# A change to a kernel

A Trainium2 kernel in raw Bass. Each change is traced through the code before it is run; then its result is given, and at the end why.

## The inputs

From the reference program:

~~~python
kernel_name = 'mk_flamingo_gated_d2_seqx_r8_b286d2'
~~~

The reference program's inputs, by name, type and shape:

~~~text
x: float32 [4, 256, 128]
ctx_512: float32 [4, 512, 64]
g_xattn: float32 [2]
g_ffn: float32 [2]
L0_xattn_Wk: float32 [128, 128]
L0_xattn_bk: float32 [128]
L0_xattn_Wq: float32 [128, 128]
L0_xattn_bq: float32 [128]
L0_xattn_Wv: float32 [128, 128]
L0_xattn_bv: float32 [128]
L0_xattn_Wck: float32 [64, 128]
L0_xattn_bck: float32 [128]
L0_xattn_Wcq: float32 [128, 128]
L0_xattn_bcq: float32 [128]
L0_xattn_Wcv: float32 [64, 128]
L0_xattn_bcv: float32 [128]
L0_xattn_Wp: float32 [128, 128]
L0_xattn_bp: float32 [128]
L0_ffn_gate_w: float32 [8, 128]
L0_ffn_wi_gate: float32 [8, 512, 128]
L0_ffn_wi_up: float32 [8, 512, 128]
L0_ffn_wo: float32 [8, 128, 512]
L1_xattn_Wq: float32 [128, 128]
L1_xattn_bq: float32 [128]
L1_xattn_Wk: float32 [64, 128]
L1_xattn_bk: float32 [128]
L1_xattn_Wv: float32 [64, 128]
L1_xattn_bv: float32 [128]
L1_ffn_Wg: float32 [8, 128]
L1_ffn_bg: float32 [8]
L1_ffn_w1: float32 [8, 256, 128]
L1_ffn_w2: float32 [8, 128, 128]
~~~

## The kernel

This version passes the check below. Parts that the changes do not touch are left out, as marked.

~~~python
import math
from contextlib import ExitStack
import concourse.bass as bass
from concourse import mybir
F32 = mybir.dt.float32
BF16 = mybir.dt.bfloat16
U32 = mybir.dt.uint32
ALU = mybir.AluOpType
ACT = mybir.ActivationFunctionType
AX = mybir.AxisListType
P = 128
BANK = 512
# ... lines 13 to 18 left out
def flamingo_gated_kernel(nc, a, out):
    B, S, D = a["x"].shape
# ... lines 21 to 24 left out
    NT = B * S // P
    QT = S // P
    NC = B * SC // P
    CT = SC // P
    TOK = B * S
    E = a["L0_ffn_gate_w"].shape[0]
    NF0 = a["L0_ffn_wi_gate"].shape[1] // P
    NF1 = a["L1_ffn_w1"].shape[1] // 2 // P
    CAPACITY = max(int(TOK / E * CAPACITY_FACTOR), 1)
    assert D == P and QT == 2 and CT == 4 and NF1 == 1 and NF0 == 4 and E == 8 and HD == 8
# ... lines 35 to 39 left out
    KW = S + SC
# ... lines 41 to 48 left out
    with ctx:
# ... lines 50 to 83 left out
        ones_b = sb("ones_b", [P, KW], BF16)
        iota_e = sb("iota_e", [P, E])
        half_neg = sb("half_neg", [P, NT])
        table = sb("table", [P, 1])
# ... lines 88 to 98 left out
        parts = sb("parts", [P, B, 3, XW], BF16)
        qcat = sb("qcat", [P, B, PAIR, QW], BF16)
        kcat = sb("kcat", [P, B, PAIR, KW], BF16)
        zeros = sb("zeros", [P, ZW])
        v_aug = sb("v_aug", [P, NT + NC, H, HA])
        N_P_PARTS = P_BATCHES * 3 * XW // (2 * BANK)
        N_P_MORE = NPT - 2 * (2 * XW // BANK) - N_P_PARTS
        p_more = sb("p_more", [P, N_P_MORE * BANK])
        p_slots = [x.rearrange("p (s n) -> p s n", n=BANK)[:, i, :]
                   for x, m in ((qk[:, :, :].rearrange("p s n -> p (s n)"), 2 * XW // BANK),
                                (qk_r[:, :, :].rearrange("p s n -> p (s n)"), 2 * XW // BANK),
                                (p_more[:, :], N_P_MORE),
                                (parts[:, 0:P_BATCHES].rearrange("p b c n -> p (b c n)")[:, 0:N_P_PARTS * 2 * BANK]
                                 .bitcast(F32), N_P_PARTS)) for i in range(m)]
        ot_sb = sb("ot_sb", [P, BANK])
# ... lines 114 to 137 left out
        EW = 3 * NF0 * P
        N_SPARE = 2
        assert KW * PAIR // 2 == 2 * EW
        SLOTS = 2 * CAPACITY
        NST = 3
        ST_ROWS = (P, P, SLOTS - 2 * P)
        assert 0 < ST_ROWS[2] <= P and SLOTS % 64 == 0
        HALF = D // 2
        assert ST_ROWS[2] == HALF
        ZROWS = E * SLOTS
# ... lines 148 to 156 left out
        rank_off = sb("rank_off", [P, NST])
# ... lines 158 to 166 left out
        raw = [raw_f(e).rearrange("p (m n d) -> p m n d", m=3, n=NF0) for e in range(E)]
        w_t = [w_t_f(e).rearrange("p (m f) -> p m f", m=3) for e in range(E)]
        hh = q_place(0, 2 * NF0 * SLOTS).rearrange("p (s f k) -> p s f k", s=2, f=NF0)
        hh1 = q_place(0, 2 * BANK).rearrange("p (s k) -> p s k", s=2)
        xs_t = p_more[:, 0:2 * SLOTS].rearrange("p (s k) -> p s k", s=2)
        AFTER_HH = 2 * NF0 * SLOTS
# ... lines 173 to 176 left out
        sg = qk_r[:, :, SC:SC + BANK]
        acc = k_place(3, 0, NT * D).rearrange("p (t d) -> p t d", t=NT)
        v1 = q_place(AFTER_HH + 6 * D + NC * P, NC * D).rearrange("p (t d) -> p t d", t=NC)
        q1_t = qk[:, :, SC:SC + BANK]
        def q1_of(first, end):
            return q1_t[:, first // (BANK // P), first % (BANK // P) * P:first % (BANK // P) * P + (end - first) * P]
# ... lines 183 to 189 left out
        psum = ctx.enter_context(nc.psum_tensor("psum", [P, 8 * BANK], F32))
        def bank(i, n=1):
            return psum[:, i * BANK:(i + n) * BANK]
# ... lines 193 to 201 left out
        pad_in = [sem(f"pad_in{n}") for n in range(B)]
        perm_in = sem("perm_in")
        tanh_in = sem("tanh_in")
        stats_in = [sem(f"stats_in{i}") for i in range(4)]
        rstd_in = [sem(f"rstd_in{i}") for i in range(4)]
# ... lines 207 to 215 left out
        cat_in = [sem(f"cat_in{n}") for n in range(B)]
# ... lines 217 to 219 left out
        mrow_in = [sem(f"mrow_in{n}") for n in range(2 * B)]
# ... lines 221 to 252 left out
        got_in = [[sem(f"got_in{s}{k}") for k in range(2)] for s in range(3)]
# ... lines 254 to 257 left out
        wt_in = [sem(f"wt_in{i}") for i in range(2)]
        gu_full = [sem(f"gu_full{i}") for i in range(2)]
        sg_in = [sem(f"sg_in{i}") for i in range(2)]
        hh_in = [sem(f"hh_in{i}") for i in range(2)]
        dn_full = [sem(f"dn_full{i}") for i in range(2)]
        dn_taken = [sem(f"dn_taken{i}") for i in range(2)]
        kv1_full = sem("kv1_full")
        kv1_act = sem("kv1_act")
# ... lines 266 to 284 left out
        assert NC // 4 == B
        jobs = [(kind, 0) for kind in ("ct", "ck", "xt", "bias", "q", "k")]
        for b in range(1, B):
            jobs += [(kind, b) for kind in ("xt", "ct", "q", "k", "ck")]
        N_FIRST = len(jobs) - 5
        for b in range(B):
# ... lines 291 to 295 left out
        def job_at(kind, index):
            return jobs.index((kind, index))
# ... lines 298 to 301 left out
        NPART = 2 * B
# ... lines 303 to 310 left out
            return late[:1] + cross[:PP] + early + cross[PP:] + late[1:]
        TURN_LAG = 2
        N1 = len(units_of(0))
        pass1 = []
        for n in range(NPART):
            u = units_of(n)
            if n:
                u.insert(TURN_LAG, ("turn", n - 1))
            pass1 += u
        turn_at = {u[1]: i for i, u in enumerate(pass1) if u[0] == "turn"}
        turn_at[NPART - 1] = len(pass1)
        split_after = {b: max(i for i, u in enumerate(pass1) if u[0] != "turn" and u[1] == b)
                       for b in range(NPART)}
        LEAD = N1 + 7
        def pass1_before(step):
            return min(len(pass1), LEAD + -(-step * (N1 + 1) // (3 * PP)))
        NHEAD = B * H
        def q_cols(kind):
            return kind * S
        def k_cols(kind):
            return kind * S
        NHT = TOK // BANK
        TPH = BANK // P
        EARLY = 3 * QT
        EARLY_AT = dict(rows=81, project=83, turn=89, router=91, count=94)
        BACK = ((0, 2), (2, 4), (4, 8))
        ROWS_AT, QUERIES_AT = 1, 2
        def groups_of(i):
            return {0: ((0, 2), (2, 4), (4, 8)), 1: ((0, EARLY), (EARLY, 8)), 2: BACK}.get(i, ((0, 4), (4, 8)))
        def expert_weights(e):
            return [a["L0_ffn_wi_gate"][e].rearrange("(n f) d -> f n d", f=P),
                    a["L0_ffn_wi_up"][e].rearrange("(n f) d -> f n d", f=P),
                    a["L0_ffn_wo"][e].rearrange("d (n f) -> d n f", f=P)]
        block = ctx.enter_context(nc.Block())
        O_BANK = 7
        TAKE_AT = 9
        N_ZERO = 2
        FAR = 1.0e6
        N_CONSTS = 14
        DOWN_AFTER = 1
        KV1_BANK = [2, 3, 4, 5] * 2
        N_IN_LATE = 10
        N_IN_WCK, N_IN_WQ, N_IN_W = 2, 6, 7
        UNITS1 = [(s, e) for s in range(NHT) for e in range(E)]
        CHOOSE_AFTER, WEIGH_AFTER = 2, 3
        HALF_AFTER, ROUTER_AFTER = 1, 2
        DN_BANK = [6, 7, 1, 0]
        W_BANK = [2, 4, 5, 6]
# ... lines 359 to 365 stand in the diff
            return bank(GU_BANK[i % 3] + m)[:, 0:SLOTS]
        def down_bank(e, t):
            return bank(LAST_DOWN[t] if e == E - 1 else 6)
        WEIGH_AT = 16
        def taken_after(i):
            return 0 if i < WEIGH_AFTER else min(i, 2 * (i - WEIGH_AFTER) + 1)
        LG_BANK = [(1, 3), (0,)]
        LAST_UNIT = NHT * E - 1
        LAST_PIECES = 2
        PIECE, TPP = BANK // LAST_PIECES, TPH // LAST_PIECES
        COUNT_BANK = [0, 7]
        GW_AT = 2 * P
        RSTD_AFTER, RSTD_PUT = 3 * H + 2 * QUAD - 1, 7
        def every(cat, b, r):
            return cat[r:P:GROUP, b]
        def lay_out_q(b):
            for r in range(NPROD):
                yield every(qcat, b, r), parts[:, b, Q_PART[r], 0:QW]
        def lay_out_k(b, first, end):
            for r in range(NPROD):
                yield every(kcat, b, r)[:, :, first:end], parts[:, b, K_PART[r], QW + first:QW + end]
        SPLIT_DVE = 2
        SPLIT_POOL = 1
        def wait_laid(eng, b):
            eng.wait_ge(cat_in[b], 16 * 2 * NPROD)
            if b == 0:
                eng.wait_ge(self_in, 16 * NPROD)
        NG = NHEAD // QUAD
        STEPS = 3 * QUAD // 2
        TURN_AT, TURN_TAIL = 4, 1
        ROUNDS_AT = ((0,), (1, 2), (3,), (4,), (5,), ())
        TAIL = NG - 5
        assert pass1_before(STEPS * (TAIL + 2)) == len(pass1)
        TURN_BANK = 3
        LAST_TURN = STEPS * (TAIL + 2) + 1
        O_BANKS = (O_BANK, 2)
        def o_bank(n):
            return O_BANKS[max(n - TAIL, 0) % 2]
        s2_place, ot_place = {}, {}
        for step in range(STEPS * (NG + 1)):
            if step < STEPS * NG:
                for par in range(PAR):
                    s2_place[2 * step + par] = len(s2_place) + len(ot_place)
            if step % STEPS == TURN_AT and 2 * STEPS <= step < (TAIL + 2) * STEPS:
                ot_place[step // STEPS - 2] = len(s2_place) + len(ot_place)
        def s2_bank(place):
            return bank(S2_BANK + place % S2_RING)
        def unit_of(head, part):
            return 6 * (head // 2) + 2 * part + head % 2
        @block.sync
        def _(sp):
# ... lines 417 to 423 left out
            def pad(b):
                for r in (M_ROW, M_ROW + 1):
                    sp.dma_start(every(kcat, b, r), ones_b[:, :]).then_inc(pad_in[b], 16)
# ... lines 427 to 495 left out
            for e in range(E):
                first = e * SLOTS
                sp.dma_start(xs[:, e, 0:2, :], rows_in[first:first + 2 * P, :].rearrange("(p t) d -> p t d", t=2))\
                    .then_inc(xs_in[e], 16)
                sp.dma_start(xs[0:ST_ROWS[2], e, 2, :], rows_in[first + 2 * P:first + SLOTS, :]).then_inc(xs_in[e], 16)
# ... lines 501 to 508 left out
            for s, (first, end) in enumerate(BACK):
                for k in range(2):
                    sp.dma_start(got[:, k, first:end, :], back[k, :, first:end, :]).then_inc(got_in[s][k], 16)
            out_v = out.rearrange("b (t p) d -> p (b t) d", p=P)
            done_tiles = [(0, TPH)] + [(TPH + c * TPP, TPH + (c + 1) * TPP) for c in range(LAST_PIECES)]
            for n, (first, end) in enumerate(done_tiles):
                sp.wait_ge(dn_taken[1], E if n == 0 else LAST_UNIT + n)
# ... lines 516 to 518 left out
        def _(pool):
# ... lines 520 to 528 left out
            const(pool.memset(half_neg[:, :], -0.5))
            const(pool.memset(c_t[DC:DC + 1, 0:SC], 1.0))
            pool.memset(ones_b[:, :], 1.0).then_inc(zero_in, 1)
            def rstd_group(i, first, end):
                tiles = slice(first, end)
                pool.wait_ge(stats_in[i], end)
                link(pool.tensor_scalar(ln_rstd[:, tiles], ln_mv[:, tiles, 1], EPS, None, ALU.add))
                pool.tensor_tensor(ln_rstd[:, tiles], ln_rstd[:, tiles], half_neg[:, tiles],
                                   ALU.pow).then_inc(rstd_in[i], 1)
# ... lines 538 to 541 left out
            pool.wait_ge(rstd_in[0], 1)
# ... lines 543 to 551 left out
            const(pool.affine_select(out=upto_b[:, :], in_=ones_b[:, 0:P], pattern=[[1, P]], compare_op=ALU.is_ge,
# ... lines 553 to 567 left out
            for b in range(SPLIT_DVE, B):
# ... lines 569 to 619 left out
            def put(t, k):
                pool.indirect_dma_start(out=rows_in[0:E * SLOTS, :],
                                        out_offset=bass.IndirectOffsetOnAxis(ap=put_at[:, k, t:t + 1], axis=0),
                                        in_=h_rows[:, t, :], in_offset=None, bounds_check=E * SLOTS - 1,
# ... lines 624 to 635 left out
            for e in range(E):
                pool.wait_ge(dn_taken[0], e + 1)
                for t in range(NST):
                    if e == E - 1 and t > 0:
                        pool.wait_ge(dn_taken[0], E + t)
# ... lines 641 to 650 left out
        def _(act):
# ... lines 652 to 661 left out
            act.activation(table[:, :], half_neg[:, 0:1], ACT.Exp)
# ... lines 663 to 665 left out
            for j, (kind, i) in enumerate(jobs):
# ... lines 667 to 687 left out
                if kind == "ct":
                    act.activation(c_t[0:DC, i * BANK:(i + 1) * BANK], src[0:DC, :], ACT.Copy).then_inc(job_act, 1)
                elif kind == "xt":
                    act.activation(h_t[:, i * S:(i + 1) * S], src[:, 0:S], ACT.Copy).then_inc(job_act, 1)
                elif kind == "bias":
                    act.activation(b_col[:, :], src[:, 0:3], ACT.Copy).then_inc(job_act, 1)
                elif kind == "q":
# ... lines 695 to 698 left out
                elif kind == "k":
                    act.activation(dst[:, QW:QW + S], src[:, 0:S], ACT.Identity,
                                   bias=b_col[:, B_K:B_K + 1]).then_inc(job_act, 1)
                elif kind == "bv":
                    act.activation(bp_v[:, :], src[:, 0:D], ACT.Copy).then_inc(job_act, 1)
                elif kind == "v":
# ... lines 705 to 707 left out
                elif kind == "cv":
# ... lines 709 to 722 left out
            act.wait_ge(parts_in, B)
            parts_under = {}
            for i in range(N_P_PARTS):
                for n in range(i * 2 * BANK // (3 * XW), ((i + 1) * 2 * BANK - 1) // (3 * XW) + 1):
# ... lines 727 to 734 left out
            for u in range(3 * NHEAD):
                head, w = 2 * (u // 6) + u % 2, (S + P if u % 6 < 2 else BANK)
# ... lines 737 to 741 left out
                act.activation(p_slots[u % NPT][:, 0:w], s2_bank(s2_place[u])[:, 0:w], ACT.Exp,
# ... lines 743 to 748 left out
            def take_ht(i):
                act.wait_ge(ht_full[i], 1)
                act.activation(h_t[:, 0:BANK], bank(0), ACT.Copy).then_inc(ht_act[i], 1)
            def weigh():
                act.wait_ge(gap_in[0], 2)
                act.activation(e_gap[:, :], gap[:, :], ACT.Exp).then_inc(e_gap_in[0], 1)
            def take_weights(e, j):
                k = 3 * e + j
                act.wait_ge(tr_full[0], k + 1)
                if j == 0 and e >= 2:
                    act.wait_ge(tr_full[0], 3 * (e - 1))
                act.activation(w_t[e][:, j, :], bank(W_BANK[k % N_W]), ACT.Copy).then_inc(wt_in[0], 1)
            def routed_experts():
                def take_down(e):
                    act.wait_ge(dn_full[0], e + 1)
                    if e >= 2:
                        act.wait_ge(eo_out[e % 2], 48 * (e // 2))
                    act.activation(eo[:, e % 2, 0:2], bank(6)[:, 0:2 * D].rearrange("p (t d) -> p t d", t=2), ACT.Copy)
                    for side in range(2):
                        ins = act.activation(eo[0:HALF, e % 2, 2, side * HALF:(side + 1) * HALF],
                                             bank(6)[side * HALF:(side + 1) * HALF, 2 * D:2 * D + HALF], ACT.Copy)
                    ins.then_inc(dn_taken[0], 1)
                for e in range(E):
                    for f in range(NF0):
                        i = NF0 * e + f
                        act.wait_ge(gu_full[0], i + 1)
                        if i >= 2:
                            act.wait_ge(hh_in[0], i - 1)
                        act.activation(sg[:, i % 2, 0:SLOTS], gate_up_bank(i, 0), ACT.Silu).then_inc(sg_in[0], 1)
                        if f == DOWN_AFTER and e > 0:
                            take_down(e - 1)
                act.wait_ge(eo_out[(E - 1) % 2], 48 * ((E - 1) // 2))
                for t in range(NST - 1):
                    act.wait_ge(dn_full[0], E + t)
                    act.activation(eo[:, (E - 1) % 2, t], down_bank(E - 1, t)[:, t * D:(t + 1) * D],
                                   ACT.Copy).then_inc(dn_taken[0], 1)
                act.wait_ge(dn_full[0], E + 2)
                for side in range(2):
                    ins = act.activation(eo[0:HALF, (E - 1) % 2, 2, side * HALF:(side + 1) * HALF],
                                         down_bank(E - 1, 2)[side * HALF:(side + 1) * HALF, 2 * D:2 * D + HALF], ACT.Copy)
                ins.then_inc(dn_taken[0], 1)
            def dense_experts():
                take_ht(3)
                act.activation(table[:, :], half_neg[:, 0:1], ACT.Silu)
                for i in range(LAST_UNIT):
                    act.wait_ge(gu_full[1], i + 1)
                    if i >= 2:
                        act.wait_ge(hh_in[1], i - 1)
                    act.activation(sg[:, i % 2, :], bank(2 + 2 * (i % 2)), ACT.Silu).then_inc(sg_in[1], 1)
                act.wait_ge(hh_in[1], LAST_UNIT - 1)
                for c in range(LAST_PIECES):
                    cols = slice(c * PIECE, (c + 1) * PIECE)
                    act.wait_ge(gu_full[1], LAST_UNIT + c + 1)
                    act.activation(sg[:, LAST_UNIT % 2, cols], bank(2 + 2 * ((LAST_UNIT + c) % 2))[:, cols],
                                   ACT.Silu).then_inc(sg_in[1], 1)
            for n in range(3 * E):
# ... lines 805 to 812 stand in the diff
                if j < B:
                    act.activation(k1_t[:, j * BANK:(j + 1) * BANK], src, ACT.Copy).then_inc(kv1_act, 1)
# ... lines 815 to 820 stand in the diff
                               ACT.Copy).then_inc(wt_in[1], 1)
            def take_rows(s):
                first, end = BACK[s]
                act.wait_ge(ht_full[2], s + 1)
                act.activation(h_t[:, first * P:end * P], bank(HT_BANK)[:, 0:(end - first) * P],
                               ACT.Copy).then_inc(ht_act[2], 1)
            def take_queries(s):
                first, end = BACK[s]
                act.wait_ge(q1_full, s + 1)
                act.activation(q1_of(first, end), bank(Q1_BANK)[:, 0:(end - first) * P], ACT.Identity,
                               bias=b1_col[:, :]).then_inc(q1_act, 1)
            def exp1(t):
                act.wait_ge(nm1_in, t + 1)
                if t >= 2:
                    act.wait_ge(p1t_full, t - 1)
                act.activation(p1[:, t % 2, :], bank(t % 2), ACT.Exp, bias=s1_nmax[:, t:t + 1],
                               accum_out=s1_sum[:, t:t + 1]).then_inc(p1_in, 1)
            def take_turned1(t):
                act.wait_ge(p1t_full, t + 1)
# ... lines 840 to 856 stand in the diff
                take_turned1(t)
                if t == ROWS_AT:
                    take_rows(2)
                if t == QUERIES_AT:
                    take_queries(2)
            dense_experts()
        @block.vector
        def _(dve):
            link = linker(dve, dve_step)
            def permute(dst, src):
                dve.tensor_copy(dst.rearrange("k (par d pair) -> k par d pair", pair=PAIR, par=PAR),
                                src[:, :].rearrange("k (pair par d) -> k par d pair", pair=PAIR, par=PAR))\
                   .then_inc(perm_in, 1)
            def halves(s):
                return range(s * TPH, (s + 1) * TPH)
            def statistics(i, s, x):
                tiles = range(*groups_of(i)[s])
                for t in tiles:
                    ins = dve.bn_stats(ln_stats[:, t, :], x[:, t, :])
                link(ins)
                for t in tiles:
                    dve.bn_aggr(ln_mv[:, t, :], ln_stats[:, t, :]).then_inc(stats_in[i], 1)
            def normalise(i, s, x):
                dve.wait_ge(rstd_in[i], s + 1)
                for t in range(*groups_of(i)[s]):
                    dve.tensor_scalar(h_sb[:, t, :], x[:, t, :], ln_mv[:, t, 0:1], ln_rstd[:, t:t + 1],
                                      ALU.subtract, ALU.mult).then_inc(h_in[i], 1)
            dve.memset(zeros[:, :], 0.0).then_inc(zero_in, 1)
            dve.wait_ge(in_x[0], 16)
            statistics(0, 0, x_sb)
            dve.wait_ge(in_wck, 16 * N_IN_WCK)
            permute(w_perm[0:DC + 1, 3, :], w_ck)
            normalise(0, 0, x_sb)
            dve.wait_ge(in_wq, 16 * N_IN_WQ)
            for dst, src in ((b_perm[:, :], b_rows), (w_perm[:, 0, :], w_q), (w_perm[:, 1, :], w_cq), (w_perm[:, 2, :], w_k)):
                permute(dst, src)
            dve.wait_ge(in_x[1], 16)
            statistics(0, 1, x_sb)
            def split(b, first, end, last):
                cols = slice(first, end)
                link(dve.tensor_copy(parts[:, b, 0, cols], qk[:, b, cols]))
                ins = dve.tensor_tensor(qk_r[:, b, cols], qk[:, b, cols], parts[:, b, 0, cols], ALU.subtract)
                if last:
                    ins.then_inc(rest_in, 1)
                    dve.wait_ge(rest_in, b + 1)
                else:
                    link(ins)
                link(dve.tensor_copy(parts[:, b, 1, cols], qk_r[:, b, cols]))
                ins = dve.tensor_tensor(parts[:, b, 2, cols], qk_r[:, b, cols], parts[:, b, 1, cols], ALU.subtract)
                ins.then_inc(parts_in if last else early_in, 1)
# ... lines 907 to 985 left out
            def take_ht(i):
                dve.wait_ge(ht_full[i], 2)
                dve.tensor_copy(h_t[:, BANK:TOK], bank(1)).then_inc(ht_dve[i], 1)
# ... lines 989 to 1023 left out
            def route(group, first, end):
# ... lines 1025 to 1027 left out
                link(dve.scalar_tensor_tensor(out=of(slot_base), in0=of(top_f), scalar=float(SLOTS),
# ... lines 1029 to 1044 left out
            def ways_back():
                for e in range(E):
                    dve.wait_ge(xs_in[e], 16 * 2)
                for rows, tiles in ((slice(0, P), slice(0, 2)), (slice(0, ST_ROWS[2]), slice(2, NST))):
# ... lines 1049 to 1055 left out
            def routed_experts():
                def take_rows(e):
                    dve.wait_ge(xt_full, e + 1)
                    dve.tensor_copy(xs_t[:, e % 2, :], bank(7)[:, 0:SLOTS]).then_inc(xt_in, 1)
                take_rows(0)
                for e in range(E):
                    for f in range(NF0):
                        i = NF0 * e + f
                        if f == 2 and e + 1 < E:
                            take_rows(e + 1)
                        dve.wait_ge(sg_in[0], i + 1)
                        if f == 0 and e >= 2:
                            dve.wait_ge(dn_full[0], e - 1)
                        dve.tensor_tensor(hh[:, e % 2, f, 0:SLOTS], gate_up_bank(i, 1),
                                          sg[:, i % 2, 0:SLOTS], ALU.mult).then_inc(hh_in[0], 1)
                    if e == 0:
                        ways_back()
            def add_back(s, k):
                dve.wait_ge(got_in[s][k], 16)
# ... lines 1075 to 1078 left out
            def dense_experts():
# ... lines 1080 to 1087 left out
                def take_down(n):
                    s, e = UNITS1[n]
                    dve.wait_ge(dn_full[1], n + 1)
                    if e > 0:
                        dve.wait_ge(dn_taken[1], n)
                    for t in range(TPH):
                        ins = add_down(n, t)
                    ins.then_inc(dn_taken[1], 1)
                for i in range(LAST_UNIT):
                    dve.wait_ge(sg_in[1], i + 1)
                    if i >= 2:
                        dve.wait_ge(dn_full[1], i - 1)
                    dve.tensor_tensor(hh1[:, i % 2, :], bank(3 + 2 * (i % 2)), sg[:, i % 2, :],
                                      ALU.mult).then_inc(hh_in[1], 1)
# ... lines 1102 to 1112 left out
                dve.wait_ge(dn_full[1], n - 1)
                for c in range(LAST_PIECES):
                    cols = slice(c * PIECE, (c + 1) * PIECE)
                    dve.wait_ge(sg_in[1], n + c + 1)
                    dve.tensor_tensor(hh1[:, n % 2, cols], bank(3 + 2 * ((n + c) % 2))[:, cols], sg[:, n % 2, cols],
                                      ALU.mult).then_inc(hh_in[1], 1)
                    if c == 0:
                        take_down(n - 1)
                dve.wait_ge(dn_taken[1], n)
                for c in range(LAST_PIECES):
                    dve.wait_ge(dn_full[1], n + c + 1)
                    for t in range(c * TPP, (c + 1) * TPP):
                        ins = add_down(n, t, c)
                    ins.then_inc(dn_taken[1], 1)
# ... lines 1127 to 1161 left out
            routed_experts()
# ... lines 1163 to 1165 left out
            def row_statistics(t):
                dve.wait_ge(x3_in, t + 1)
                ins = dve.bn_stats(ln_stats[:, t, :], x1_sb[:, t, :])
                if t % TPH == TPH - 1:
                    link(ins)
                    for n in range(t + 1 - TPH, t + 1):
                        dve.bn_aggr(ln_mv[:, n, :], ln_stats[:, n, :]).then_inc(stats_in[3], 1)
# ... lines 1173 to 1207 left out
        def _(pe):
            pe.wait_ge(consts, 1)
            def project(j):
# ... lines 1211 to 1219 left out
                elif kind == "ct":
# ... lines 1221 to 1223 left out
                elif kind == "bias":
                    pe.wait_ge(perm_in, 5)
                    ins = pe.transpose(dst[:, 0:3], b_perm[:, :], ident[0:3, 0:3])
                elif kind == "q":
# ... lines 1228 to 1231 left out
                elif kind == "k":
                    ins = pe.matmul(dst[:, 0:S], w_perm[:, 2, :],
                                    h_t[:, i * S:(i + 1) * S], start=True, stop=True)
                elif kind == "ck":
# ... lines 1236 to 1241 left out
                elif kind == "v":
# ... lines 1243 to 1248 left out
                elif kind == "bv":
# ... lines 1250 to 1266 left out
            def pass1_unit(i):
# ... lines 1268 to 1282 left out
                if kind != "cross":
                    w = BANK // heads
                    for turn in range(2):
                        for n in range(heads):
                            for par in range(PAR):
                                rows = slice(64 * par, 64 * par + 64)
                                shift = slice(64 * (1 + par - turn), 64 * (1 + par - turn) + P)
                                pe.matmul(bank(first + par)[:, (n + 1) * w - P:(n + 1) * w], ident_w[rows, shift],
                                          mask_w[rows, shift], start=(turn == 0 and n == 0), stop=False,
                                          skip_group_check=True)
                for n in range(heads):
                    for par in range(PAR):
# ... lines 1295 to 1299 left out
                        elif kind == "late":
                            ins = pe.matmul(dst[:, n * S:(n + 1) * S], q[:, P:S], k[:, 0:S], start=False, stop=True,
                                            skip_group_check=True)
                        else:
                            ins = pe.matmul(dst[:, n * P:(n + 1) * P], q[:, 0:P], k[:, 0:P], start=False, stop=True,
                                            skip_group_check=True)
                ins.then_inc(s1_full, 1)
            def scores2(step):
# ... lines 1308 to 1314 left out
                for c in range(2):
                    for par in range(PAR):
# ... lines 1317 to 1322 left out
                        elif c == 0:
# ... lines 1324 to 1328 left out
            def values(n, r, heads=range(QUAD)):
# ... lines 1330 to 1339 left out
                elif r == 2:
                    pe.wait_ge(p_in, s2_place[3 * QUAD * (n + 1) - 1] + 1)
                for j in heads:
# ... lines 1343 to 1352 left out
                    ins = pe.matmul(bank(o_bank(n))[32 * j:32 * j + HA, cols], v_aug[:, v, h, :], p,
                                    start=r in (0, 2), stop=r in (1, ROUNDS - 1), skip_group_check=True)
# ... lines 1355 to 1407 left out
            def count_rows(group, first, end):
# ... lines 1409 to 1411 left out
                pe.matmul(dst, upto_b[:, :], pick_b[:, :, first:end, :], start=True, stop=False, skip_group_check=True)
                for d in range(1, end):
                    skip = max(d - first, 0)
                    ins = pe.matmul(dst[:, :, skip:n, :], ones_b[:, 0:P], pick_b[:, :, first + skip - d:end - d, :],
                                    start=False, stop=(d == end - 1), skip_group_check=True)
                ins.then_inc(count_full, 1)
            def route_early(step):
# ... lines 1419 to 1427 left out
                elif step == EARLY_AT["project"]:
# ... lines 1429 to 1431 left out
                elif step == EARLY_AT["turn"]:
                    turn_rows(h_sb, h_ready, ht_full[1], 0, 0, 4)
                    turn_rows(h_sb, h_ready, ht_full[1], 1, 4, EARLY)
                elif step == EARLY_AT["router"]:
                    route_rows(2, LG_BANK[0][0], 0, EARLY)
                elif step == EARLY_AT["count"]:
# ... lines 1438 to 1451 left out
                    turn_values(n - 2)
                route_early(step)
            for r in range(ROUNDS):
                values(NG - 1, r, range(0, 2))
            turn_values(NG - 2)
            for r in range(ROUNDS):
                values(NG - 1, r, range(2, QUAD))
            pe.wait_ge(p_in, len(s2_place) + len(ot_place))
            def transpose_weights(e, j):
                k = 3 * e + j
                if j == 0:
                    pe.wait_ge(raw_in[e], 48)
                if k >= N_W:
                    pe.wait_ge(wt_in[0], k - N_W + 1)
                for f in range(NF0):
                    ins = pe.transpose(bank(W_BANK[k % N_W])[:, f * P:(f + 1) * P], raw[e][:, j, f, :], ident[:, :])
                ins.then_inc(tr_full[0], 1)
            turned = [0]
            def turn_weights(n):
                for i in range(n):
                    transpose_weights(turned[0] // 3, turned[0] % 3)
                    turned[0] += 1
            turn_weights(1)
            turn_values(NG - 1)
            turn_weights(2)
            turn_rows(y_sb, y_ready, yt_full, 0, EARLY, NT)
            turn_weights(1)
            project_rows(3, 1, 0, EARLY, NT)
            turn_weights(6)
            def transpose_half(i, s):
                for t in range(TPH):
                    pe.wait_ge(h_in[i], s * TPH + t + 1)
                    ins = pe.transpose(bank(s)[:, t * P:(t + 1) * P], h_sb[:, s * TPH + t, :], ident[:, :])
                ins.then_inc(ht_full[i], 1)
            def router():
                for t in range(NT):
                    pe.wait_ge((ht_act if t < TPH else ht_dve)[3], 1)
                    ins = pe.matmul(bank(LG_BANK[1][0])[:, t * E:(t + 1) * E], h_t[:, t * P:(t + 1) * P], gw_t[:, 1, :],
                                    start=True, stop=True)
                ins.then_inc(lg_full[1], 1)
            def routed_experts():
                def transpose_rows(e):
                    pe.wait_ge(xs_in[e], 16 * 2)
                    if e > 0:
                        pe.wait_ge(xt_in, e)
                    for t in range(NST):
                        m = ST_ROWS[t]
                        ins = pe.transpose(bank(7)[:, t * P:t * P + m], xs[0:m, e, t, 0:D], ident[0:m, 0:m])
# ... lines 1500 to 1516 stand in the diff
                                            hh[:, e % 2, f, 2 * P:SLOTS], w_t[e][:, 2, first:first + HALF],
                                            start=(f == 0), stop=(f == NF0 - 1), skip_group_check=True)
                    ins.then_inc(dn_full[0], 1)
                transpose_rows(0)
                for e in range(E):
                    for f in range(NF0):
# ... lines 1523 to 1531 stand in the diff
                            ins = pe.matmul(gate_up_bank(i, m), w_t[e][:, m, f * P:(f + 1) * P],
                                            xs_t[:, e % 2, :], start=True, stop=True)
                        ins.then_inc(gu_full[0], 1)
                        if f == DOWN_AFTER and e > 0:
# ... lines 1536 to 1542 stand in the diff
                    pe.wait_ge(hh_in[1], n + 1)
                    if n >= 4:
                        pe.wait_ge(dn_taken[1], n - 3)
                    if n < 4 and DN_BANK[n] == LG_BANK[1][0]:
                        pe.wait_ge(gap_in[1], 1)
                    for t in range(TPH):
                        ins = pe.matmul(bank(DN_BANK[n % 4])[:, t * P:(t + 1) * P], hh1[:, n % 2, t * P:(t + 1) * P],
                                        w1_t[:, e, 2, :], start=True, stop=True)
                    ins.then_inc(dn_full[1], 1)
                for i, (s, e) in enumerate(UNITS1[:LAST_UNIT]):
                    if e == 0:
                        pe.wait_ge([ht_act, ht_dve][s][3], 1)
                    if i == 1:
                        pe.wait_ge(x3_in, NT)
                    if i >= 2:
                        pe.wait_ge(hh_in[1], i - 1)
                    for m in range(2):
                        ins = pe.matmul(bank(2 + 2 * (i % 2) + m), w1_t[:, e, m, :],
                                        h_t[:, s * BANK:(s + 1) * BANK], start=True, stop=True)
                    ins.then_inc(gu_full[1], 1)
                    if i == ROUTER_AFTER:
                        router()
                    if i > 0:
                        go_down(i - 1)
                    if i == HALF_AFTER:
                        transpose_half(3, 1)
                n = LAST_UNIT
                s, e = UNITS1[n]
                pe.wait_ge(hh_in[1], n - 1)
                for c in range(LAST_PIECES):
                    first = s * BANK + c * PIECE
                    for m in range(2):
                        ins = pe.matmul(bank(2 + 2 * ((n + c) % 2) + m)[:, c * PIECE:(c + 1) * PIECE], w1_t[:, e, m, :],
                                        h_t[:, first:first + PIECE], start=True, stop=True)
                    ins.then_inc(gu_full[1], 1)
                    if c == 0:
                        go_down(n - 1)
                for c in range(LAST_PIECES):
                    pe.wait_ge(hh_in[1], n + c + 1)
                    pe.wait_ge(dn_taken[1], n + c - 3)
                    for t in range(c * TPP, (c + 1) * TPP):
                        ins = pe.matmul(bank(DN_BANK[(n + c) % 4])[:, t * P:(t + 1) * P],
                                        hh1[:, n % 2, t * P:(t + 1) * P], w1_t[:, e, 2, :], start=True, stop=True)
                    ins.then_inc(dn_full[1], 1)
            turn_rows(h_sb, h_ready, ht_full[1], 0, EARLY, NT)
            turn_weights(1)
            route_rows(3, LG_BANK[0][1], EARLY, NT)
# ... lines 1590 to 1599 stand in the diff
                else:
                    for c in range(CT):
                        tok = (CT * (j - B) + c) * P
                        ins = pe.matmul(dst[:, c * P:(c + 1) * P], c_t[:, tok:tok + P], w1_v[:, :],
                                        start=True, stop=True)
# ... lines 1605 to 1620 stand in the diff
                    pe.wait_ge(ht_act[2], s)
                for t in range(first, end):
                    pe.wait_ge(h_in[2], t + 1)
                    ins = pe.transpose(bank(HT_BANK)[:, (t - first) * P:(t - first + 1) * P], h_sb[:, t, :], ident[:, :])
                ins.then_inc(ht_full[2], 1)
            def queries1(s):
                first, end = BACK[s]
                pe.wait_ge(ht_act[2], s + 1)
                if s > 0:
                    pe.wait_ge(q1_act, s)
                pe.matmul(bank(Q1_BANK)[:, 0:(end - first) * P], w1_q[:, :], h_t[:, first * P:end * P],
                          start=True, stop=True).then_inc(q1_full, 1)
            def scores1(t):
                pe.wait_ge(q1_act, next(s + 1 for s, (first, end) in enumerate(BACK) if t < end))
                if t >= 2:
                    pe.wait_ge(p1_in, t - 1)
                b = t // QT
                pe.matmul(bank(t % 2), q1_of(t, t + 1), k1_t[:, b * SC:(b + 1) * SC],
# ... lines 1639 to 1674 stand in the diff
                if t == QUERIES_AT:
                    queries1(2)
                if t >= 1:
                    values1(t - 1)
                if t == ROWS_AT:
                    turn_back(2)
            transpose_half(3, 0)
            values1(NT - 1)
            dense_experts()
_INS = ['x', 'ctx_512', 'g_xattn', 'g_ffn', 'L0_xattn_Wk', 'L0_xattn_bk', 'L0_xattn_Wq', 'L0_xattn_bq', 'L0_xattn_Wv',
        'L0_xattn_bv', 'L0_xattn_Wck', 'L0_xattn_bck', 'L0_xattn_Wcq', 'L0_xattn_bcq', 'L0_xattn_Wcv', 'L0_xattn_bcv',
        'L0_xattn_Wp', 'L0_xattn_bp', 'L0_ffn_gate_w', 'L0_ffn_wi_gate', 'L0_ffn_wi_up', 'L0_ffn_wo', 'L1_xattn_Wq',
        'L1_xattn_bq', 'L1_xattn_Wk', 'L1_xattn_bk', 'L1_xattn_Wv', 'L1_xattn_bv', 'L1_ffn_Wg', 'L1_ffn_bg',
        'L1_ffn_w1', 'L1_ffn_w2']
def kernel(**inputs):
    import numpy as _np
    import concourse.bacc as _bacc
    from concourse import mybir as _mybir
    from concourse.bass_utils import run_bass_kernel_spmd as _run
    nc = _bacc.Bacc("TRN2", target_bir_lowering=False, num_devices=1)
    arrays, aps = {}, {}
    for name in _INS:
        arr = _np.ascontiguousarray(inputs[name])
        arrays[f"in_{name}_dram"] = arr
        aps[name] = nc.dram_tensor(f"in_{name}_dram", arr.shape, _mybir.dt.from_np(arr.dtype),
                                   kind="ExternalInput").ap()
    out = nc.dram_tensor("out_0_dram", inputs["x"].shape, _mybir.dt.float32, kind="ExternalOutput").ap()
    flamingo_gated_kernel(nc, aps, out)
    r = _run(nc, [arrays], core_ids=[0])
    return r.results[0]["out_0_dram"]
~~~

## The check

Each version is built for the chip and then run in the instruction-level simulator with its race detector on. The run must end, and the outputs must be finite and agree with the reference within bounds. A version can fail by a data race, a semaphore race, a deadlock, NaN or inf, wrong values, a read of memory that it has not written, or a refusal by the build. The simulator fills memory that was never written with NaN and refuses most reads of bytes that still belong to an earlier tile.

## Change 1, to the kernel above

~~~diff
--- before.py
+++ after.py
@@ -359,7 +359,7 @@
         N_W = len(W_BANK)
         W_LAST = {b: max(k for k in range(3 * E) if W_BANK[k % N_W] == b) for b in W_BANK}
         HT_BANK, Q1_BANK = 7, 6
-        W1_BANK = [0, 1, 0, 1, 2, 3, 4, 5]
+        W1_BANK = [2, 3, 4, 5] * 2
         LAST_DOWN = [6, 7, 1]
         GU_BANK = [2, 4, 0]
         def gate_up_bank(i, m):
@@ -805,8 +805,6 @@
                 if n == WEIGH_AT:
                     weigh()
                 take_weights(n // 3, n % 3)
-            routed_experts()
-            act.activation(table[:, :], half_neg[:, 0:1], ACT.Exp)
             for j in range(2 * B):
                 act.wait_ge(kv1_full, j + 1)
                 src = bank(KV1_BANK[j])
@@ -815,6 +813,9 @@
                 else:
                     dst = v1[:, CT * (j - B):CT * (j - B + 1), :]
                     act.activation(dst, src.rearrange("p (t d) -> p t d", t=CT), ACT.Copy).then_inc(kv1_act, 1)
+            routed_experts()
+            act.activation(table[:, :], half_neg[:, 0:1], ACT.Exp)
+            act.activation(table[:, :], half_neg[:, 0:1], ACT.Exp)
             def take_weights1(e):
                 act.wait_ge(tr_full[1], e + 1)
                 act.activation(w1_t[:, e], bank(W1_BANK[e])[:, 0:3 * P].rearrange("p (m f) -> p m f", m=3),
@@ -840,17 +841,13 @@
                 if t >= 2:
                     act.wait_ge(o1_full, t - 1)
                 act.activation(p1_t[:, t % 2, :], bank(2 + t % 2), ACT.Copy).then_inc(p1t_in, 1)
-            for e in range(4):
+            for e in range(E):
                 take_weights1(e)
             take_rows(0)
-            take_weights1(4)
             take_queries(0)
-            take_weights1(5)
             take_rows(1)
-            take_weights1(6)
             exp1(0)
             take_queries(1)
-            take_weights1(7)
             for t in range(NT):
                 if t + 1 < NT:
                     exp1(t + 1)
@@ -1500,17 +1497,30 @@
                     ins.then_inc(xt_full, 1)
                 def go_down(e):
                     pe.wait_ge(wt_in[0], 3 * (e + 1))
-                    pe.wait_ge(hh_in[0], NF0 * (e + 1))
                     if e > 0:
                         pe.wait_ge(dn_taken[0], e)
-                    last = e == E - 1
+                    pe.wait_ge(hh_in[0], NF0 * (e + 1))
                     for t in range(NST - 1):
                         for f in range(NF0):
                             ins = pe.matmul(down_bank(e, t)[:, t * D:(t + 1) * D], hh[:, e % 2, f, t * P:(t + 1) * P],
                                             w_t[e][:, 2, f * P:(f + 1) * P], start=(f == 0), stop=(f == NF0 - 1))
-                        if last:
-                            ins.then_inc(dn_full[0], 1)
                     for f in range(NF0):
+                        for side in range(2):
+                            first = f * P + side * HALF
+                            ins = pe.matmul(down_bank(e, 2)[side * HALF:(side + 1) * HALF, 2 * D:2 * D + HALF],
+                                            hh[:, e % 2, f, 2 * P:SLOTS], w_t[e][:, 2, first:first + HALF],
+                                            start=(f == 0), stop=(f == NF0 - 1), skip_group_check=True)
+                    ins.then_inc(dn_full[0], 1)
+                def go_down_last():
+                    e = E - 1
+                    pe.wait_ge(dn_taken[0], e)
+                    for f in range(NF0):
+                        pe.wait_ge(hh_in[0], NF0 * e + f + 1)
+                        for t in range(NST - 1):
+                            ins = pe.matmul(down_bank(e, t)[:, t * D:(t + 1) * D], hh[:, e % 2, f, t * P:(t + 1) * P],
+                                            w_t[e][:, 2, f * P:(f + 1) * P], start=(f == 0), stop=(f == NF0 - 1))
+                            if f == NF0 - 1:
+                                ins.then_inc(dn_full[0], 1)
                         for side in range(2):
                             first = f * P + side * HALF
                             ins = pe.matmul(down_bank(e, 2)[side * HALF:(side + 1) * HALF, 2 * D:2 * D + HALF],
@@ -1523,9 +1533,12 @@
                         i = NF0 * e + f
                         if f == 0:
                             pe.wait_ge(wt_in[0], max(3 * e + 2, W_LAST[2] + 1))
+                            if e == 0:
+                                pe.wait_ge(kv1_act, 2 * B - 2)
                             pe.wait_ge(xt_in, e + 1)
                         if i == 1:
                             pe.wait_ge(wt_in[0], 3 * E)
+                            pe.wait_ge(kv1_act, 2 * B)
                         if i >= 3:
                             pe.wait_ge(hh_in[0], i - 2)
                         for m in range(2):
@@ -1536,7 +1549,7 @@
                             go_down(e - 1)
                         if f == 2 and e + 1 < E:
                             transpose_rows(e + 1)
-                go_down(E - 1)
+                go_down_last()
             def dense_experts():
                 def go_down(n):
                     s, e = UNITS1[n]
@@ -1590,10 +1603,11 @@
             turn_weights(3)
             count_rows(1, EARLY, NT)
             turn_weights(3 * E - turned[0])
-            routed_experts()
             def context(j):
                 if j >= 4:
                     pe.wait_ge(kv1_act, j - 3)
+                elif KV1_BANK[j] in W_LAST:
+                    pe.wait_ge(wt_in[0], W_LAST[KV1_BANK[j]] + 1)
                 dst = bank(KV1_BANK[j])
                 if j < B:
                     ins = pe.matmul(dst, w1_k[:, :], c_t[:, j * SC:(j + 1) * SC], start=True, stop=True)
@@ -1605,16 +1619,18 @@
                 ins.then_inc(kv1_full, 1)
             for j in range(2 * B):
                 context(j)
+            routed_experts()
             pe.wait_ge(raw1_in, 16 * 3)
             pe.wait_ge(wt_in[0], 3 * E)
-            pe.wait_ge(dn_taken[0], E + 2)
-            pe.wait_ge(got_in[0][0], 16)
             def turn_weights1(e):
-                if e >= 2:
-                    pe.wait_ge(wt_in[1], e - 1)
+                if e >= 4:
+                    pe.wait_ge(wt_in[1], e - 3)
                 for m in range(3):
                     ins = pe.transpose(bank(W1_BANK[e])[:, m * P:(m + 1) * P], raw1[:, e, m, :], ident[:, :])
                 ins.then_inc(tr_full[1], 1)
+            def unread(n):
+                for _ in range(n):
+                    pe.matmul(bank(0), ones_b[:, 0:P], ones_b[:, 0:BANK], start=True, stop=True)
             def turn_back(s):
                 first, end = BACK[s]
                 if s > 0:
@@ -1639,36 +1655,38 @@
                           start=True, stop=True).then_inc(sc1_full, 1)
             def values1(t):
                 pe.wait_ge(p1t_in, t + 1)
-                if t < 2:
-                    pe.wait_ge(wt_in[1], W1_BANK.index(4 + t) + 1)
-                else:
+                if t >= 2:
                     pe.wait_ge(x3_in, t - 1)
                 for c in range(CT):
                     ins = pe.matmul(bank(4 + t % 2)[:, 0:D], p1_t[:, t % 2, c * P:(c + 1) * P], v1[:, CT * (t // QT) + c, :],
                                     start=(c == 0), stop=(c == CT - 1))
                 ins.then_inc(o1_full, 1)
-            for e in range(4):
+            for e in range(E):
                 turn_weights1(e)
+            unread(4)
+            pe.wait_ge(got_in[0][0], 16)
+            unread(7)
+            pe.wait_ge(stats_in[2], 2)
+            unread(5)
+            pe.wait_ge(rstd_in[2], 1)
+            unread(3)
+            pe.wait_ge(dn_taken[0], E + 2)
             turn_back(0)
-            pe.wait_ge(kv1_act, 2 * B)
-            turn_weights1(4)
+            unread(2)
             queries1(0)
-            turn_weights1(5)
-            pe.wait_ge(wt_in[1], 4)
+            unread(2)
             scores1(0)
             turn_back(1)
-            turn_weights1(6)
             scores1(1)
             queries1(1)
-            turn_weights1(7)
             for t in range(NT):
                 if 0 < t < NT - 1:
                     scores1(t + 1)
                 pe.wait_ge(p1_in, t + 1)
                 if t >= 2:
                     pe.wait_ge(p1t_in, t - 1)
-                else:
-                    pe.wait_ge(wt_in[1], W1_BANK.index(2 + t) + 1)
+                elif t == 0:
+                    pe.wait_ge(wt_in[1], E)
                 for c in range(CT):
                     ins = pe.transpose(bank(2 + t % 2)[:, c * P:(c + 1) * P], p1[:, t % 2, c * P:(c + 1) * P], ident[:, :])
                 ins.then_inc(p1t_full, 1)
~~~

### Trace

**Step 1. The hunks.**
- `W1_BANK` becomes `[2, 3, 4, 5] * 2`; `LAST_DOWN` stays `[6, 7, 1]` and `GU_BANK` stays `[2, 4, 0]`.
- ACT: the `kv1` copies (banks 2 to 5, `k1_t`, `v1`, `kv1_act`) move ahead of `routed_experts()`; one more Exp into `table`.
- ACT: all eight `take_weights1` come first, then rows, queries and `exp1`.
- PE: `go_down` no longer treats the last expert; a new `go_down_last` has `f` outermost, waits `hh_in[0]` per `f`, and uses banks 6, 7, 1.
- PE: waits on `kv1_act` at `i == 0` and `i == 1`.
- PE: `context` moves ahead of `routed_experts()`, with a wait on `W_LAST`.
- PE: `turn_weights1` waits from `e >= 4`; `unread(n)` writes bank 0 from `ones_b`; waits on `got_in`, `stats_in[2]`, `rstd_in[2]`, `dn_taken[0]` are spread out.
- PE: the `wt_in[1]` waits in `values1`, `scores1` and the turns become one wait for `E` at `t == 0`.

**Step 2. Sizes.** `NHT * BANK = TOK` and the two halves of `h_t` give TOK 1024; QT 2 gives S 256, so B 4, NT 8, NC 16. `ST_ROWS[2] == HALF` is 64, so SLOTS is 256 + 64 = 320. NF0 is 4 and E is 8, so `i` runs 0 to 31.

**Step 3. Context before the experts.** Do banks 2 to 5 clash with weight turning? `W_BANK` is [2, 4, 5, 6], so `W_LAST` is 20, 21, 22, 23. `context(0)` waits `wt_in[0] >= 21`, `context(2)` 22, `context(3)` 23. `context(1)` takes bank 3, absent from `W_LAST`. Its earlier use is `route_rows(3, LG_BANK[0][1], ...)`, and `count_rows(1, ...)` follows it; the wait inside that function is left out, so this one cannot be decided here. From j = 4, `kv1_act >= j - 3` frees each bank.

On ACT, 24 `take_weights` precede the copies, and PE finishes `turn_weights` before `context`. No cycle appears. The places of `k1_t`, `raw` and `w_t` relative to `v1` are in lines left out.

**Step 4. Entry to the experts.** At i = 0, `gate_up` writes banks 2 and 3; their last context jobs are j = 4 and 5, and `kv1_act >= 6` covers both. At i = 1, banks 4 and 5 (j = 6 and 7) are covered by `kv1_act >= 8`. At i = 2, banks 0 and 1 hold no context result.

**Step 5. `go_down`, e = 0 to 6.** The waits only swap order. All tiles go to bank 6 one group after another, and ACT's `take_down` frees it through `dn_taken[0] >= e`. At e = 3, PE waits 12, 3 and 16. Unchanged in meaning.

**Step 6. `go_down_last`, accumulation groups.** Do interleaved groups clear each other? t = 0 is in bank 6, t = 1 in bank 7, and the sides are in bank 1 on partitions 0-63 and 64-127. The Trainium skill's PSUM page says a first matmul clears the bits of its bank in the quadrants written; these four groups share none. Sums survive. The dropped `wt_in[0]` wait is covered by `pe.wait_ge(wt_in[0], 3 * E)` at i = 1.

**Step 7. `go_down_last`, bank 1 at f = 0.** Who last used banks 6, 7 and 1?
- Bank 6: `take_down(6)`, covered by `pe.wait_ge(dn_taken[0], e)` with e = 7.
- Bank 7: `take_rows(7)`, covered by `xt_in >= 8` at i = 28.
- Bank 1: `gate_up_bank(i, 1)` is `bank(GU_BANK[i % 3] + 1)`. 29 % 3 = 2, giving bank 0 + 1 = 1. So unit 29's up product sits in bank 1, columns 0:320.

DVE reads it in `dve.tensor_tensor(hh[:, e % 2, f, 0:SLOTS], gate_up_bank(i, 1), ...)` for i = 29, which raises `hh_in[0]` to 30. In `go_down_last`, f = 0 waits `hh_in[0] >= 28 + 0 + 1 = 29`, which is unit 28 finished. It then writes bank 1, columns 256:320, on both partition halves with `start=True`. Those columns lie within the 0:320 that DVE reads for unit 29.

**Step 8. Is there another order between the two?** PE's earlier waits: i = 30 needs `hh_in >= 28`, i = 31 needs `hh_in >= 29`; neither reaches 30. `go_down(6)` waits 28.

`dn_taken[0] >= 7` comes from ACT's `take_down(6)`, called at e = 7, f = 1, after Silu of i = 29. Before it ACT has waited `hh_in >= i - 1 = 28`. ACT's wait for 30 is at i = 31, after `take_down(6)`. So that chain shows only that unit 29's Silu is done, not DVE's product.

`xt_in >= 8` comes from DVE before unit 26's product (`f == 2` at e = 6). Nothing else that PE waits on follows DVE's product for unit 29. The wait that does, `hh_in >= 30`, comes at f = 1, after the f = 0 writes. The old code waited `NF0 * (e + 1)`, 32, before any write.

Once Silu 29 ends, DVE's multiply and ACT's three copies run in parallel. ACT may well be slower, so the data may come out right; the order is still missing. The PSUM page also makes a TensorE write and a VectorE read in one bank and quadrant a collision.

**Step 9. The remaining PE places.** `turn_weights1` uses banks 2 to 5 after `hh_in >= 32` was waited at f = 3, so all gate and up readers are done; for e = 4, `wt_in[1] >= 1` frees bank 2, and for e = 7, 4 frees bank 5.

`unread` writes bank 0, whose last reader was Silu 29, covered likewise. `ones_b` has 768 columns, is bf16, and is already a `count_rows` operand, so the shapes are legal. `scores1(0)` follows on the same engine, and matmuls complete in program order.

`dn_taken[0]` totals 7 + 2 + 1 = 10 = E + 2, so the wait before `turn_back(0)` can be met and frees 7, 6 and 1. `stats_in[2] >= 2` and `rstd_in[2] >= 1` depend on DVE and Pool after the returned rows, not on these PE instructions.

**Step 10. Tail.** At t = 0, `wt_in[1] >= E` precedes writes to banks 2 and 3, and `values1(0)` follows it, so banks 4 and 5 are free too. ACT issues all eight `take_weights1` before `take_rows(0)`, matching PE's order. No deadlock. The place of `w1_t` is left out, so its earlier write relative to `got_in` is not settled.

**Step 11. Weighing.** The definite fault is the bank 1 pair: PE's f = 0 write in `go_down_last` against DVE's read for unit 29, with `hh_in[0] >= 29` one short. Overlapping bytes, two engines, no order. A race detector should report it; values would probably be right in simulated timing. The uncertainty is whether the detector judges by order or by the observed schedule.

Verdict before the run: it fails with a data race (chance of passing: 13 in 100).

### Result

The version failed with a data race.

~~~text
PsumBankConflict: PSUM bank conflict (core 0): PE WRITE(psum) and the earlier DVE READ(psum) both use PSUM bank 1, partitions 0-31, and nothing orders them: the earlier instruction is DVE instruction #319 and engine PE is only synchronized with DVE instructions through #318.
Prior Instruction I-2218 : DVE TensorTensor wait:S[sg_in0]>=30 out=[dt.float32@qcat_set+1600:[[8192, 128], [1, 320]]] in=[dt.float32@psum_set+512:[[4096, 128], [1, 320]], dt.float32@qk_r_set+1792:[[2560, 128], [1, 320]]] op=AluOpType.mult  update:S[hh_in0]++1
Current Instruction I-4908 :  PE Matmult out=[dt.float32@psum_set+768:[[4096, 64], [1, 64]]] in=[dt.float32@kcat_set+8704:[[12288, 128], [1, 64]], dt.float32@qcat_set+1536:[[8192, 128], [1, 64]]] start_tensor_calc=True stop_tensor_calc=False tile_size=(128, 64) tile_position=(0, 0) 
~~~

## Trying a fix

Steps 7 and 8 found this. DVE #319 is the unit 29 multiply reading psum+512 for 320 columns; the PE write at psum+768 is bank 1, columns 256:320. PE is synchronized only through #318, so the side matmuls at f = 0 need `hh_in[0]` at 30.

~~~diff
--- before.py
+++ after.py
@@ -1522,4 +1522,6 @@
                             if f == NF0 - 1:
                                 ins.then_inc(dn_full[0], 1)
+                        if f == 0:
+                            pe.wait_ge(hh_in[0], NF0 * e + 2)
                         for side in range(2):
                             first = f * P + side * HALF
~~~

At f = 0 the new wait asks for 28 + 2 = 30, so unit 29's read of bank 1 is ordered before both side groups; banks 6 and 7 may still start at 29. No deadlock arises, since the gate and up matmuls through unit 31 are already issued. The later `f` waits stand. The remaining risk is a hidden fault after this point, mainly the earlier write of `w1_t`, whose place is not printed. Chance of passing: 87 in 100.

The patched version failed with a data race.

~~~text
RaceCondition: Single-core race (core 0)
WRITE(table) without proper synchronization with prior op WRITE(table) which is Activation instruction #358, but this WRITE is only synchronized with Activation instructions through #353.
Prior Instruction I-1480 : ACT Activation out=[dt.float32@table_set:[[1, 128], [1, 1]]] in=[dt.float32@half_neg_set:[[8, 128], [1, 1]], 0, 1, 0] func=ActivationFunctionType.Exp 
Current Instruction I-1481 : ACT Activation out=[dt.float32@table_set:[[1, 128], [1, 1]]] in=[dt.float32@half_neg_set:[[8, 128], [1, 1]], 0, 1, 0] func=ActivationFunctionType.Exp 
~~~

### A second try, on top of the first

The PSUM message on bank 1 is gone and another fault that it hid now shows. After `routed_experts()` the change leaves two adjacent lines `act.activation(table[:, :], half_neg[:, 0:1], ACT.Exp)`. The message names them as I-1480, the prior write and Activation #358, and I-1481, the current write of the same `table` element in each of 128 partitions. The current write is synchronized only through #353, so #358 is not covered: neither instruction raises a semaphore and no wait stands between them. The kernel before the change had one such line there; the extra one, counted in step 1 but not examined, set this off. A repair can be a semaphore wait or an explicit drain between the writes, or only one write. Both compute the same function from the same column into the same place, so dropping the copy is the smaller cure and loses no result.

~~~diff
--- before.py
+++ after.py
@@ -815,5 +815,4 @@
                     act.activation(dst, src.rearrange("p (t d) -> p t d", t=CT), ACT.Copy).then_inc(kv1_act, 1)
             routed_experts()
-            act.activation(table[:, :], half_neg[:, 0:1], ACT.Exp)
             act.activation(table[:, :], half_neg[:, 0:1], ACT.Exp)
             def take_weights1(e):
~~~

With one Exp left, the write has the same predecessor in `table` as in the passing kernel, and the Silu in `dense_experts()` follows many waits. No semaphore count changes, because neither copy incremented one. The moved context jobs and the `wt_in[0]` waits keep their places. What remains open is the later part: `w1_t` is now filled before `got_in[0][0]` is waited for, and its place is not printed. Chance of passing: 86 in 100.

The patched version passed the check.

The pass confirms both repairs: the side matmuls at f = 0 follow unit 29's read, and one Exp into `table` is left after `routed_experts()`. The patched version was not run on a chip. The first cure delays the half-tile groups, which may no longer overlap unit 29's product; the tiles in banks 6 and 7 may still start at 29. The second gives up the added Exp. No further place to mend shows in the printed lines.

## Why change 1 failed

The deciding rule is the one that step 8 takes from the Trainium skill's PSUM page: TensorE writing while VectorE reads one bank and quadrant is a collision, with an error and wrong data. A run on the chip can therefore go wrong whenever the two overlap; how often they do was not measured. In the earlier passing kernel `go_down` waited `NF0 * (e + 1)` = 32 before any write, which protected bank 1.

The second fault has its own rule, and it comes from the message: the detector asks for an order between two ScalarE writes of the same bytes, and position in the instruction stream did not count as one. TensorE differs: the matmuls of `unread` write bank 0 one after another with no wait between them, and the patched version passed with them. Before the change a single Exp stood there, so no such pair existed. The two Exps compute the same value, so the unordered pair could not change what `table` holds; the check fails it for the missing order.

The trace in hindsight. Steps 7 and 8 decided the first fault. The second was missed: step 1 lists "one more Exp into `table`", but no later step asks what orders the two writes, and step 11 names only the bank 1 pair.

Step 1 puts one of the removed `wt_in[1]` waits in `scores1`; that wait stood before the call `scores1(0)`, outside the function. Step 5's "one group after another" is false for the two half tiles: their groups alternate at each `f`, in bank 6 on separate quadrants, so no sum is lost and the order is as before.

The result settles step 11's doubt: the detector judges by order, naming #318 against #319. The patched version's pass shows no failure in that run from the points of steps 3 and 10 that rest on left-out lines (the wait in `count_rows` that may free bank 3, the places of `k1_t`, `raw` and `w_t` relative to `v1`, the place of `w1_t`).

To carry over. When a loop is turned so that accumulation starts after fewer finished units, check for each output bank which unit last read it, and compare that unit's semaphore value with the first trip's wait. Here the rotating gate and up banks met the fixed `LAST_DOWN` bank one unit too early. Follow a duplicated instruction too: for two ScalarE writes of one place, being on one engine did not count as an order in this check.
